# A change to a kernel

A Trainium2 kernel in raw Bass. Each change is traced through the code before it is run; then its result is given, and at the end why.

## The inputs

From the reference program:

~~~python
kernel_name = 'mk_adj_resnorm_d4_adj_r2_b6daa0'
~~~

The reference program's inputs, by name, type and shape:

~~~text
x: float32 [32, 256, 384]
adj: bool [32, 256, 256]
L0_gnn_W: float32 [12, 384, 32]
L0_gnn_b: float32 [32]
L0_gnn_w_src: float32 [12, 32, 1]
L0_gnn_w_dst: float32 [12, 32, 1]
L0_gnn_H_w: float32 [384, 384]
L0_gnn_H_b: float32 [384]
L1_gnn_Wq: float32 [384, 384]
L1_gnn_bq: float32 [384]
L1_gnn_Wk: float32 [384, 384]
L1_gnn_bk: float32 [384]
L1_gnn_Wv: float32 [384, 384]
L1_gnn_bv: float32 [384]
L1_gnn_Wf: float32 [384, 384]
L1_gnn_bf: float32 [384]
L2_gnn_Wq: float32 [384, 384]
L2_gnn_bq: float32 [384]
L2_gnn_Wk: float32 [384, 384]
L2_gnn_bk: float32 [384]
L2_gnn_Wv: float32 [384, 384]
L2_gnn_bv: float32 [384]
L2_gnn_Wf: float32 [384, 384]
L2_gnn_bf: float32 [384]
L3_gnn_Wq: float32 [384, 384]
L3_gnn_bq: float32 [384]
L3_gnn_Wk: float32 [384, 384]
L3_gnn_bk: float32 [384]
L3_gnn_Wv: float32 [384, 384]
L3_gnn_bv: float32 [384]
L3_gnn_Wf: float32 [384, 384]
L3_gnn_bf: float32 [384]
~~~

## The kernel

This version passes the check below. Parts that the changes do not touch are left out, as marked.

~~~python
import concourse.bass as bass
from concourse import mybir
from contextlib import ExitStack
F32 = mybir.dt.float32
F32R = mybir.dt.float32r
BF16 = mybir.dt.bfloat16
U8 = mybir.dt.uint8
ALU = mybir.AluOpType
ACT = mybir.ActivationFunctionType
P = 128
B, N, D = 32, 256, 384
NT = N // P
DC = D // P
HALVES = B // 2
EPS = 1e-5
GAT_HEADS, GAT_DIM = 12, 32
HEADS, HEAD_DIM = 6, 64
LAYERS = 3
NEG = -9000000000000000.0
MASKED_GAT = -1e30
BIG = 3e38
START = 4
def at(per_unit, half, u, n):
    return half * (2 * per_unit) + (u * per_unit + n + START)
def start(eng, *sems):
    for s in sems:
        eng.sem_inc(s, START)
def f32(ap):
    return ap.bitcast(F32)
def every_slot(eng, first, slot):
    last = first + (HALVES - 1)
    slot(None, (first, 0), None)
    slot((first, 0), (first, 1), None)
    with eng.Fori(0, HALVES - 1) as pair:
        half = first + pair
        slot((half, 1), (half + 1, 0), (half, 0))
        slot((half + 1, 0), (half + 1, 1), (half, 1))
    slot((last, 1), None, (last, 0))
    slot(None, None, (last, 1))
def behind(cur, prev, heads, j, lag):
    unit, h = (cur, j - lag) if j >= lag else (prev, j - lag + heads)
    return (*unit, h) if unit else None
def held(eng, sem, value, passed):
    eng.wait_ge(sem, value)
    eng.sem_inc(passed, 1)
def product(pe, out, a, b, first=True, last=True):
    pe.matmul(out, a[1], b[0], start=first, stop=False)
    pe.matmul(out, a[0], b[1], start=False, stop=False)
    return pe.matmul(out, a[0], b[0], start=False, stop=last)
def gat_phase(nc, x, adj, y, w, w_sd, b_row, hb_row, ident_dram, sel_dram, fold_dram):
    STEPS = 9
    GROUPS = GAT_HEADS // 2
    with ExitStack() as ctx:
        def sb(name, shape, dt=F32):
            return ctx.enter_context(nc.sbuf_tensor("g_" + name, shape, dt))
        def sem(name):
            return ctx.enter_context(nc.semaphore("g_" + name))
# ... lines 58 to 89 left out
        mix = sb("mix", [P, NT, D])
        stats = sb("stats", [P, NT, 6])
        mv = sb("mv", [P, NT, 2])
        var = sb("var", [P, NT])
        rstd = sb("rstd", [P, NT])
        out_sb = [sb(f"out{p}", [P, NT, D]) for p in range(2)]
        z_ps = [ctx.enter_context(nc.psum_tensor(f"g_z{i}", [P, NT, N], F32)) for i in range(2)]
        pt_ps = [ctx.enter_context(nc.psum_tensor(f"g_pt{i}", [P, NT, N], F32)) for i in range(2)]
        cx_ps = [ctx.enter_context(nc.psum_tensor(f"g_cx{i}", [P, 512], F32)) for i in range(2)]
        pj_ps = [ctx.enter_context(nc.psum_tensor(f"g_pj{i}", [P, 512], F32)) for i in range(2)]
        passed = sem("passed")
        x_loaded = [sem(f"x_loaded{p}") for p in range(2)]
        stored = [sem(f"stored{p}") for p in range(2)]
# ... lines 103 to 105 left out
        mask_ready, x_share, x_used = sem("mask_ready"), sem("x_share"), sem("x_used")
        pj_made = sem("pj_made")
        pj_hi = sem("pj_hi")
        hi_copied = sem("hi_copied")
        pj_read = sem("pj_read")
        back_made, back_read = sem("back_made"), sem("back_read")
        scores, lrelu, maxed = sem("scores"), sem("lrelu"), sem("maxed")
        exped, inverted = sem("exped"), sem("inverted")
        transposed, pt_hi_done, pt_split = sem("transposed"), sem("pt_hi_done"), sem("pt_split")
        contexts, ctx_read, ctx_bias, ctx_min, ctx_exp, elu_done = (
            sem("contexts"), sem("ctx_read"), sem("ctx_bias"), sem("ctx_min"), sem("ctx_exp"), sem("elu_done"))
        gate_done = sem("gate_done")
        gated, summed, bn, aggr = sem("gated"), sem("summed"), sem("bn"), sem("aggr")
        var_eps, rstd_done, ln_done = sem("var_eps"), sem("rstd_done"), sem("ln_done")
        X, H, TT, SD, G = 0, 2, 4, 6, 7
        PLAN = {0: X, 1: X + 1, 4: H, 5: H + 1, 6: TT, 7: TT + 1, 8: SD, 9: G, 10: G + 1}
        BACK_PLAN = {4: 0, 5: 1}
        BANK = {X: 0, X + 1: 1, H: 2, H + 1: 4, TT: 6, TT + 1: 7, SD: 8, G: 9, G + 1: 10}
        HI_STEPS = {H: 1, H + 1: 2, SD: 3}
        COPY_STEPS = {X: 1, X + 1: 2, TT: 3, TT + 1: 4}
        T_LAG, C_LAG = 2, 4
        def step(half, u, k):
            return at(STEPS, half, u, k)
        def pj_bank(u, k):
            return pj_ps[(u + 1 + BANK[k]) % 2]
# ... lines 131 to 134 left out
        def _(sp):
            def load(half, u):
                s = half * 2 + u
                sp.dma_start(x_sb[u][:, :, :], x[bass.ds(s, 1), :, :].rearrange("o (t p) d -> p (o t) d", p=P)).then_inc(x_loaded[u], 16)
                sp.dma_start(adj_sb[u][:, :, :], adj[bass.ds(s, 1), :, :].rearrange("o (t p) d -> p (o t) d", p=P)).then_inc(x_loaded[u], 16)
            def store(half, u):
                held(sp, ln_done, at(NT, half, u, NT), passed)
                sp.dma_start(y[bass.ds(half * 2 + u, 1), :, :].rearrange("o (t p) d -> p (o t) d", p=P), out_sb[u][:, :, :]).then_inc(stored[u], 16)
            start(sp, *stored)
            load(0, 0)
            for tile, source in ((ident, ident_dram), (sel, sel_dram), (fold, fold_dram), (w_stage, w), (sd_stage, w_sd)):
                sp.dma_start(tile[:], source).then_inc(consts_loaded, 16)
            for tile, row in ((b_sb, b_row), (hb_sb, hb_row)):
                sp.dma_start(tile[:, :], row.partition_broadcast(P)).then_inc(consts_loaded, 16)
            load(0, 1)
            def load_again(half, u):
                held(sp, x_used, at(1, half, u, 1), passed)
                load(half + 1, u)
            load_again(0, 0)
            load_again(0, 1)
            store(0, 0)
            with sp.Fori(0, HALVES - 2) as i:
                load_again(i + 1, 0)
                store(i, 1)
                load_again(i + 1, 1)
                store(i + 1, 0)
            store(HALVES - 2, 1)
            store(HALVES - 1, 0)
            store(HALVES - 1, 1)
            for u in range(2):
                sp.wait_ge(stored[u], 16 * HALVES + START)
        @block.gpsimd
        def _(pool):
            start(pool, mask_ready, x_share, x_used, ctx_bias, summed, rstd_done, var_eps)
            pool.memset(half_neg[:, :], -0.5).then_inc(half_ready, 1)
            for p in range(2):
                pool.memset(f32(h_split[p][:, :, :, :]), 0.0).then_inc(zeros_ready, 1)
            def make_mask(half, u, prev):
                if prev:
                    pool.wait_ge(scores, at(GAT_HEADS, *prev, GAT_HEADS))
                held(pool, x_loaded[u], half * 32 + 32, passed)
                pool.tensor_scalar(mask[u][:, :, :], adj_sb[u][:, :, :], -1.0, -MASKED_GAT, ALU.add, ALU.mult).then_inc(mask_ready, 1)
            def inverse_std(half, u, eps):
                held(pool, aggr, at(NT, half, u, NT), passed)
                pool.tensor_scalar(var[:, :], mv[:, :, 1], eps, None, ALU.add).then_inc(var_eps, 1)
                pool.wait_ge(var_eps, at(1, half, u, 1))
                pool.tensor_tensor(rstd[:, :], var[:, :], half_neg[:, :], ALU.pow).then_inc(rstd_done, 1)
            def add_bias(half, u):
                for t in range(NT):
                    pool.wait_ge(back_read, at(NT, half, u, t + 1))
                    last = pool.tensor_tensor(cx[:, t, :], cx[:, t, :], b_sb[:, :], ALU.add)
                last.then_inc(ctx_bias, 1)
            def total(half, u):
                held(pool, gated, at(1, half, u, 1), passed)
                pool.tensor_tensor(mix[:, :, :], mix[:, :, :], residual[u][:, :, :], ALU.add).then_inc(summed, 1)
            def share_of_x(half, u):
                pool.wait_ge(summed, at(1, half, u, -1))
                held(pool, gate_done, at(NT, half, u, NT), passed)
                pool.tensor_scalar(residual[u][:, :, :], gate[u][:, :, :], -1.0, 3.0, ALU.mult, ALU.add).then_inc(x_share, 1)
                pool.wait_ge(x_share, at(1, half, u, 1))
                pool.tensor_tensor(residual[u][:, :, :], residual[u][:, :, :], x_sb[u][:, :, :], ALU.mult).then_inc(x_used, 1)
            def slot(cur, nxt, prev):
                for j in range(GAT_HEADS):
                    if nxt and j == 2:
                        make_mask(*nxt, prev)
                    if cur and j == 4:
                        share_of_x(*cur)
                    if prev and j == 6:
                        add_bias(*prev)
                    if prev and j == 8:
                        total(*prev)
                    if prev and j == 10:
                        inverse_std(*prev, 4 * EPS)
            pool.wait_ge(half_ready, 1)
            every_slot(pool, 0, slot)
        def parts(u, t):
            g = h_split[u][:, t, :, :].rearrange("p (c b) n -> p c (b n)", b=2)
            firsts = (0, P + 2 * GAT_DIM)
            return [(g[:, :, f:f + GAT_DIM], g[:, :, f + GAT_DIM:f + 2 * GAT_DIM]) for f in firsts]
        @block.scalar
        def _(act):
# ... lines 216 to 221 left out
            def hi_of_step(half, u, k, prev):
                ps = pj_bank(u, k)
                act.wait_ge(pj_made, step(half, u, k) + 1)
                if k == SD:
                    act.activation(sd[u][:, :], ps[:, 0:N], ACT.Identity).then_inc(pj_hi, 1)
                    return
                t = k - H
                act.activation(th[:, t, :], ps[:, 0:D], ACT.Tanh)
                src = ps[:, 0:D].rearrange("p (c b e) -> p c b e", b=2, e=GAT_DIM)
                if prev:
                    act.wait_ge(contexts, at(GAT_HEADS, *prev, GAT_HEADS))
                for b, (hi, _) in enumerate(parts(u, t)):
                    last = act.activation(hi, src[:, :, b, :], ACT.Identity)
                last.then_inc(pj_hi, 1)
            def gate_tanh(half, u, t):
                act.wait_ge(pj_read, step(half, u, G + t) + 1)
                act.activation(gate[u][:, t, :], gate[u][:, t, :], ACT.Tanh, scale=0.5).then_inc(gate_done, 1)
            def slot(cur, nxt, prev):
                for j in range(GAT_HEADS):
                    if cur:
                        act.wait_ge(scores, at(GAT_HEADS, *cur, j + 1))
                        act.wait_ge(exped, at(GAT_HEADS, *cur, j - 2))
                        act.activation(v_sb[:, j % 3], z_ps[j % 2][:, :, :], ACT.Relu, scale=-0.8).then_inc(lrelu, 1)
                    if head := behind(cur, prev, GAT_HEADS, j, 1):
                        half, u, h = head
                        act.wait_ge(maxed, at(GAT_HEADS, half, u, h + 1))
                        act.wait_ge(transposed, at(GAT_HEADS, half, u, h - 3))
                        for t in range(NT):
# ... lines 250 to 259 left out
                    head = behind(cur, prev, GAT_HEADS, j, C_LAG)
                    if head and head[2] % 2 == 1:
                        half, u, h = head
                        c = h // 2
                        act.wait_ge(contexts, at(GAT_HEADS, half, u, h + 1))
                        act.activation(ct[u][:, c, :], cx_ps[c % 2][:, 0:N], ACT.Identity).then_inc(ctx_read, 1)
                    if prev and j == 7:
                        act.wait_ge(ctx_min, at(1, *prev, 1))
                        act.activation(ce[:, :, :], ce[:, :, :], ACT.Exp).then_inc(ctx_exp, 1)
                    if cur and j in (1, 2):
                        gate_tanh(*cur, j - 1)
            every_slot(act, 0, slot)
        @block.vector
        def _(dve):
            start(dve, pj_read, hi_copied, back_read, maxed, inverted, pt_split, ctx_min, elu_done, gated, bn, aggr, ln_done)
            dve.wait_ge(consts_loaded, 7 * 16)
            dve.tensor_copy(ident_bf[:, :], ident[:, :])
            dve.tensor_copy(sel_dst[:, :, :], sel[:, 0, :].unsqueeze(2).to_broadcast([P, GAT_HEADS, P]))
            dve.tensor_copy(sel_src[:, :, :], sel[:, 1, :].unsqueeze(2).to_broadcast([P, GAT_HEADS, N])).then_inc(consts_ready, 1)
            for m in range(2):
                dve.wait_ge(w_hi_done, m + 1)
                dve.tensor_tensor(w_lo[:, m], w_stage[:, m], f32(w_hi[:, m]), ALU.subtract).then_inc(w_split, 1)
            dve.wait_ge(w_hi_done, 3)
            dve.tensor_tensor(sd_lo[:, :, :], sd_stage[:, :, :], f32(sd_hi[:, :, :]), ALU.subtract).then_inc(w_split, 1)
            def lo_of_step(half, u, k):
                ps = pj_bank(u, k)
                if k in (G, G + 1):
                    t = k - G
                    dve.wait_ge(pj_made, step(half, u, k) + 1)
                    dve.wait_ge(x_used, at(1, half, u, -1))
                    dve.wait_ge(gated, at(1, half, u, -1))
                    dve.tensor_tensor(gate[u][:, t, :], ps[:, 0:D], hb_sb[:, :], ALU.add).then_inc(pj_read, 1)
                    return
                if k in COPY_STEPS:
                    hi, lo, first = (xt_hi, xt_lo, X) if k < H else (tt_hi, tt_lo, TT)
                    cols = slice((k - first) * P, (k - first + 1) * P)
                    src = ps[:, 0:D].rearrange("p (c n) -> p c n", c=DC)
                    dve.wait_ge(pj_made, step(half, u, k) + 1)
                    dve.tensor_copy(hi[:, :, cols], src).then_inc(hi_copied, 1)
                    dve.wait_ge(hi_copied, at(len(COPY_STEPS), half, u, COPY_STEPS[k]))
                    dve.tensor_tensor(lo[:, :, cols], src, f32(hi[:, :, cols]), ALU.subtract).then_inc(pj_read, 1)
                    return
                dve.wait_ge(pj_hi, at(len(HI_STEPS), half, u, HI_STEPS[k]))
                if k in (H, H + 1):
                    src = ps[:, 0:D].rearrange("p (c b e) -> p c b e", b=2, e=GAT_DIM)
                    for b, (hi, lo) in enumerate(parts(u, k - H)):
                        last = dve.tensor_tensor(lo, src[:, :, b, :], f32(hi), ALU.subtract)
                    last.then_inc(pj_read, 1)
                elif k == SD:
                    for q in (1, 3):
                        rows = slice(32 * q, 32 * q + 32)
                        last = dve.tensor_tensor(sd[u][rows, :], ps[rows, 0:N], f32(sd[u][rows, :]), ALU.subtract)
                    last.then_inc(pj_read, 1)
# ... lines 313 to 315 left out
            def divide(half, u, t):
                dve.wait_ge(inverted, at(1, half, u, 1))
                dve.wait_ge(back_made, at(NT, half, u, t + 1))
                dve.tensor_tensor(cx[:, t, :].rearrange("p (h e) -> p h e", e=GAT_DIM),
                                  back_bank(u)[:, 0:D].rearrange("p (h e) -> p h e", e=GAT_DIM),
                                  recs[:, u, :, t].unsqueeze(2).to_broadcast([P, GAT_HEADS, GAT_DIM]), ALU.mult).then_inc(back_read, 1)
            def elu_argument(half, u):
                dve.wait_ge(ctx_bias, at(1, half, u, 1))
                dve.tensor_scalar(ce[:, :, :], cx[:, :, :], 0.0, None, ALU.min).then_inc(ctx_min, 1)
            def elu_and_gate(half, u):
                dve.wait_ge(ctx_exp, at(1, half, u, 1))
                dve.scalar_tensor_tensor(cx[:, :, :], ce[:, :, :], -1.0, cx[:, :, :], ALU.add, ALU.max).then_inc(elu_done, 1)
                dve.wait_ge(elu_done, at(1, half, u, 1))
                dve.scalar_tensor_tensor(mix[:, :, :], gate[u][:, :, :], 1.0, cx[:, :, :], ALU.add, ALU.mult).then_inc(gated, 1)
            def statistics(half, u):
                dve.wait_ge(summed, at(1, half, u, 1))
                for t in range(NT):
                    dve.bn_stats(stats[:, t, :], mix[:, t, :]).then_inc(bn, 1)
                for t in range(NT):
                    held(dve, bn, at(NT, half, u, t + 1), passed)
                    dve.bn_aggr(mv[:, t, :], stats[:, t, :]).then_inc(aggr, 1)
            def layer_norm(half, u):
                dve.wait_ge(stored[u], half * 16 + START)
                dve.wait_ge(rstd_done, at(1, half, u, 1))
                for t in range(NT):
                    dve.tensor_scalar(out_sb[u][:, t, :], mix[:, t, :], mv[:, t, 0:1], rstd[:, t:t + 1], ALU.subtract, ALU.mult).then_inc(ln_done, 1)
            def slot(cur, nxt, prev):
                for j in range(GAT_HEADS):
                    if cur:
                        held(dve, lrelu, at(GAT_HEADS, *cur, j + 1), passed)
                        for t in range(NT):
                            last = dve.tensor_tensor_reduce(
                                out=v_sb[:, j % 3, t, :], in0=z_ps[j % 2][:, t, :], in1=v_sb[:, j % 3, t, :], scale=-1.0,
                                scalar=BIG, op0=ALU.add, op1=ALU.min, accum_out=nmax[:, cur[1], j, t:t + 1])
                        last.then_inc(maxed, 1)
                    if prev and j - 1 in BACK_PLAN:
                        divide(*prev, BACK_PLAN[j - 1])
                    if nxt and j in PLAN:
                        lo_of_step(*nxt, PLAN[j])
                    if head := behind(cur, prev, GAT_HEADS, j, T_LAG):
                        half, u, h = head
                        dve.wait_ge(pt_hi_done, at(GAT_HEADS, half, u, h + 1))
                        dve.tensor_tensor(pt_lo[:, h % 3], pt_ps[h % 2][:, :, :], f32(pt_hi[:, h % 3]), ALU.subtract).then_inc(pt_split, 1)
                    if prev and j == 2:
                        invert(*prev)
                    if prev and j == 7:
                        elu_argument(*prev)
                    if prev and j == 8:
                        elu_and_gate(*prev)
                    if prev and j == 10:
                        statistics(*prev)
                    if prev and j == 11:
                        layer_norm(*prev)
            every_slot(dve, 0, slot)
        @block.tensor
        def _(pe):
            start(pe, pj_made, back_made, scores, transposed, contexts)
            def make_step(half, u, k):
                ps = pj_bank(u, k)
                n = step(half, u, k)
                pe.wait_ge(pj_read, n if k in (H, H + 1, TT, SD) else n - 1)
                if k == TT + 1:
                    pe.wait_ge(back_read, at(NT, half, u, -NT))
                if k in (X, X + 1):
                    t = k - X
                    pe.wait_ge(x_loaded[u], half * 32 + 32)
                    for c in range(DC):
                        last = pe.transpose(ps[:, c * P:(c + 1) * P], x_sb[u][:, t, c * P:(c + 1) * P], ident[:, :])
                elif k in (H, H + 1, G, G + 1):
                    m = 0 if k in (H, H + 1) else 1
                    t = k - (H, G)[m]
                    rows = slice(t * P, (t + 1) * P)
                    for c in range(DC):
                        last = product(pe, ps[:, 0:D], (xt_hi[:, c, rows], xt_lo[:, c, rows]), (w_hi[:, m, c, :], w_lo[:, m, c, :]),
                                       first=c == 0, last=c == DC - 1)
                elif k in (TT, TT + 1):
                    t = k - TT
                    for c in range(DC):
                        last = pe.transpose(ps[:, c * P:(c + 1) * P], th[:, t, c * P:(c + 1) * P], ident[:, :])
                else:
                    for c in range(DC):
                        last = product(pe, ps[:, 0:N], (sd_hi[:, c, :], sd_lo[:, c, :]), (tt_hi[:, c, :], tt_lo[:, c, :]),
                                       first=c == 0, last=c == DC - 1)
                last.then_inc(pj_made, 1)
            def make_back(half, u, t, cur, nxt):
                if t == 0:
                    pe.wait_ge(ctx_read, at(GROUPS, half, u, GROUPS))
                    pe.wait_ge(pj_read, step(*nxt, H) if nxt else step(*(cur or (half, u)), STEPS))
                else:
                    pe.wait_ge(back_read, at(NT, half, u, t))
                for c in range(GROUPS):
                    last = pe.matmul(back_bank(u)[:, c * 2 * GAT_DIM:(c + 1) * 2 * GAT_DIM], ct[u][:, c, t * P:(t + 1) * P], fold[:, :], start=True, stop=True)
                last.then_inc(back_made, 1)
            def slot(cur, nxt, prev):
                for j in range(GAT_HEADS):
                    if cur:
                        half, u = cur
                        if j == 0:
                            pe.wait_ge(pj_read, step(half, u, SD) + 1)
                            pe.wait_ge(mask_ready, at(1, half, u, 1))
                        pe.wait_ge(maxed, at(GAT_HEADS, half, u, j - 1))
                        for t in range(NT):
                            z = z_ps[j % 2][:, t, :]
                            pe.matmul(z, sel_dst[:, j, :], sd[u][:, :], start=True, stop=False)
                            pe.matmul(z, sd[u][:, t * P:(t + 1) * P], sel_src[:, j, :], start=False, stop=False)
                            last = pe.matmul(z, ident_bf[:, :], mask[u][:, t, :], start=False, stop=True)
                        last.then_inc(scores, 1)
                    if nxt and j in PLAN:
                        make_step(*nxt, PLAN[j])
                    if head := behind(cur, prev, GAT_HEADS, j, T_LAG):
                        half, u, h = head
                        pe.wait_ge(exped, at(GAT_HEADS, half, u, h + 1))
                        pe.wait_ge(pt_split, at(GAT_HEADS, half, u, h - 1))
                        for t in range(NT):
                            for kt in range(NT):
                                last = pe.transpose(pt_ps[h % 2][:, kt, t * P:(t + 1) * P], exps[:, h % 4, t, kt * P:(kt + 1) * P], ident[:, :])
                        last.then_inc(transposed, 1)
                    if head := behind(cur, prev, GAT_HEADS, j, C_LAG):
                        half, u, h = head
                        c = h // 2
                        pe.wait_ge(pt_split, at(GAT_HEADS, half, u, h + 1))
                        if h % 2 == 0:
                            pe.wait_ge(ctx_read, at(GROUPS, half, u, c - 1))
                        for kt in range(NT):
                            for part in (pt_lo, pt_hi):
                                last = pe.matmul(cx_ps[c % 2][:, 0:N], h_split[u][:, kt, h, :], part[:, h % 3, kt, :],
                                                 start=h % 2 == 0 and kt == 0 and part is pt_lo,
                                                 stop=h % 2 == 1 and kt == NT - 1 and part is pt_hi)
                        last.then_inc(contexts, 1)
                    if prev and j in BACK_PLAN:
                        make_back(*prev, BACK_PLAN[j], cur, nxt)
# ... lines 447 to 450 left out
def attention_phase(nc, y, adj, w, b_col, b_row, ident_dram):
    STEPS = 7
    Q, K, V, O = range(4)
    with ExitStack() as ctx:
        def sb(name, shape, dt=F32):
            return ctx.enter_context(nc.sbuf_tensor("a_" + name, shape, dt))
        def sem(name):
            return ctx.enter_context(nc.semaphore("a_" + name))
# ... lines 459 to 481 left out
        mix = sb("mix", [P, NT, D])
        stats = sb("stats", [P, NT, 6])
        mv = sb("mv", [P, NT, 2])
        var = sb("var", [P, NT])
        rstd = sb("rstd", [P, NT])
        out_sb = [sb(f"out{p}", [P, NT, D]) for p in range(2)]
        s_ps = [ctx.enter_context(nc.psum_tensor(f"a_s{i}", [P, NT, N], F32)) for i in range(2)]
        pt_ps = [ctx.enter_context(nc.psum_tensor(f"a_pt{i}", [P, NT, N], F32)) for i in range(2)]
        cx_ps = [ctx.enter_context(nc.psum_tensor(f"a_cx{i}", [P, 512], F32)) for i in range(2)]
        pj_ps = [ctx.enter_context(nc.psum_tensor(f"a_pj{i}", [P, 512], F32)) for i in range(2)]
        passed = sem("passed")
        x_loaded = [sem(f"x_loaded{p}") for p in range(2)]
        stored = [sem(f"stored{p}") for p in range(2)]
# ... lines 495 to 497 left out
        mask_ready, x_biased = sem("mask_ready"), sem("x_biased")
        pj_made = sem("pj_made")
        pj_hi = sem("pj_hi")
        pj_read = sem("pj_read")
        back_made, back_read = sem("back_made"), sem("back_read")
        v_hi_done, v_split = sem("v_hi_done"), sem("v_split")
        scores, maxed, exped = sem("scores"), sem("maxed"), sem("exped")
        inverted, normed = sem("inverted"), sem("normed")
        transposed, pt_hi_done, pt_split = sem("transposed"), sem("pt_hi_done"), sem("pt_split")
        contexts, ct_hi_done, ct_split = sem("contexts"), sem("ct_hi_done"), sem("ct_split")
        bn, aggr, var_eps, rstd_done, ln_done = sem("bn"), sem("aggr"), sem("var_eps"), sem("rstd_done"), sem("ln_done")
        X, C, VS = 0, 2, 5
        HI_STEPS = VS
        BACK_AT = VS
        PLAN = {0: X, 2: C + 1, 3: C + 2, 5: VS + 1}
        LATE_PLAN = {0: X + 1, 1: C, 4: VS}
        BACK_PLAN, LATE_BACK_PLAN = {4: 1}, {3: 0}
        T_LAG, C_LAG = 2, 3
        W_DMAS = 3 * 16
        def step(half, u, k):
            return at(STEPS, half, u, k)
        def pj_bank(u, k):
            return pj_ps[(u + 1 + k) % 2]
# ... lines 521 to 527 left out
        def layers(eng, begin, slot):
            with eng.Fori(0, LAYERS) as layer:
                begin(layer)
                every_slot(eng, layer * HALVES, slot)
        @block.sync
        def _(sp):
# ... lines 534 to 569 left out
                layer_samples(layer, True)
            layer_samples(LAYERS - 1, False)
            for u in range(2):
                sp.wait_ge(stored[u], 16 * HALVES * LAYERS + START)
        @block.gpsimd
        def _(pool):
            start(pool, mask_ready, x_biased, v_split, rstd_done, var_eps)
            pool.memset(half_neg[:, :], -0.5).then_inc(half_ready, 1)
            for p in range(2):
                pool.memset(f32(v_hi[p][:, :, :, :]), 0.0).then_inc(zeros_ready, 1)
                pool.memset(f32(v_lo[p][:, :, :, :]), 0.0).then_inc(zeros_ready, 1)
            pool.wait_ge(half_ready, 1)
            pool.wait_ge(zeros_ready, 4)
            def make_mask(half, u):
                held(pool, x_loaded[u], half * 32 + 32, passed)
                pool.tensor_scalar(mask[u][:, :, :], adj_sb[u][:, :, :], -1.0, -NEG * HEAD_DIM ** 0.5, ALU.add, ALU.mult).then_inc(mask_ready, 1)
            def add_output_bias(half, u):
                pool.wait_ge(pj_made, step(half, u, C))
                pool.wait_ge(back_read, at(NT, half, u, -NT))
                for t in range(NT):
                    last = pool.tensor_tensor(residual[u][:, t, :], x_sb[u][:, t, :], br[:, 1, :], ALU.add)
                last.then_inc(x_biased, 1)
            def low_v(half, u, t):
                pool.wait_ge(v_hi_done, at(NT, half, u, t + 1))
                src = v[:, t, :].rearrange("p (h two d) -> p h two d", two=2, d=HEAD_DIM)
                for s in range(2):
                    hi, lo = (x[u][:, t, s::2, s * HEAD_DIM:(s + 1) * HEAD_DIM] for x in (v_hi, v_lo))
                    last = pool.tensor_tensor(lo, src[:, :, s, :], f32(hi), ALU.subtract)
                last.then_inc(v_split, 1)
            def inverse_std(half, u, eps):
                held(pool, aggr, at(NT, half, u, NT), passed)
                pool.tensor_scalar(var[:, :], mv[:, :, 1], eps, None, ALU.add).then_inc(var_eps, 1)
                pool.wait_ge(var_eps, at(1, half, u, 1))
                pool.tensor_tensor(rstd[:, :], var[:, :], half_neg[:, :], ALU.pow).then_inc(rstd_done, 1)
            def begin(layer):
                pool.wait_ge(b_ready, layer + 1)
            def slot(cur, nxt, prev):
                for j in range(HEADS):
                    if nxt and j == 0:
                        make_mask(*nxt)
                    if nxt and j == 5:
                        add_output_bias(*nxt)
                        for t in range(NT):
                            low_v(*nxt, t)
                    if prev and j == 4:
                        inverse_std(*prev, EPS)
            layers(pool, begin, slot)
        @block.scalar
        def _(act):
            start(act, pj_hi, v_hi_done, exped, pt_hi_done, ct_hi_done)
            def hi_of_step(half, u, k):
                ps = pj_bank(u, k)
                if k >= VS:
                    t = k - VS
                    act.wait_ge(pj_read, step(half, u, k) + 1)
                    src = v[:, t, :].rearrange("p (h two d) -> p h two d", two=2, d=HEAD_DIM)
                    for s in range(2):
                        last = act.activation(v_hi[u][:, t, s::2, s * HEAD_DIM:(s + 1) * HEAD_DIM], src[:, :, s, :], ACT.Identity)
                    last.then_inc(v_hi_done, 1)
                    return
                act.wait_ge(pj_made, step(half, u, k) + 1)
                if k < C:
                    cols = slice((k - X) * P, (k - X + 1) * P)
                    act.activation(xt_hi[:, :, cols], ps[:, 0:D].rearrange("p (c n) -> p c n", c=DC), ACT.Identity).then_inc(pj_hi, 1)
                else:
                    c = k - C
                    for m in (Q, K):
                        last = act.activation(qk_hi[u][:, c, m, :], ps[:, m * N:(m + 1) * N], ACT.Identity, bias=bc[:, m, c:c + 1])
                    last.then_inc(pj_hi, 1)
# ... lines 639 to 645 left out
            def slot(cur, nxt, prev):
                for j in range(HEADS):
                    if nxt and j - 1 in LATE_PLAN:
                        hi_of_step(*nxt, LATE_PLAN[j - 1])
                    if cur:
                        half, u = cur
                        i = (HEADS * u + j) % 4
                        act.wait_ge(maxed, at(HEADS, half, u, j + 1))
                        act.wait_ge(transposed, at(HEADS, half, u, max(j - 3, -1)))
                        for t in range(NT):
                            last = act.activation(probs[:, i, t, :], logits[:, j % 2, t, :], ACT.Exp, scale=-1.0,
                                                  bias=nmax[:, u, j, t:t + 1], accum_out=sums[:, u, j, t:t + 1])
                        last.then_inc(exped, 1)
                    if nxt and j in PLAN:
                        hi_of_step(*nxt, PLAN[j])
                    if head := behind(cur, prev, HEADS, j, T_LAG):
                        half, u, h = head
                        act.wait_ge(transposed, at(HEADS, half, u, h + 1))
                        act.wait_ge(contexts, at(HEADS, half, u, h - 1))
                        act.activation(pt_hi[:, h % 2], pt_ps[h % 2][:, :, :], ACT.Identity).then_inc(pt_hi_done, 1)
                    head = behind(cur, prev, HEADS, j, C_LAG)
                    if head and head[2] % 2 == 1:
                        half, u, h = head
                        c = h // 2
                        act.wait_ge(contexts, at(HEADS, half, u, h + 1))
                        act.wait_ge(back_made, at(NT, half, u, 0))
                        act.activation(ct_hi[:, c, :], cx_ps[(3 * u + c) % 2][:, 0:N], ACT.Identity).then_inc(ct_hi_done, 1)
            layers(act, begin, slot)
        @block.vector
        def _(dve):
            start(dve, pj_read, back_read, maxed, inverted, normed, pt_split, ct_split, bn, aggr, ln_done)
            def lo_of_step(half, u, k):
                ps = pj_bank(u, k)
                if k >= VS:
                    t = k - VS
                    dve.wait_ge(pj_made, step(half, u, k) + 1)
                    dve.wait_ge(v_split, at(NT, half, u, 0))
                    dve.tensor_tensor(v[:, t, :], ps[:, 0:D], br[:, 0, :], ALU.add).then_inc(pj_read, 1)
                    return
                dve.wait_ge(pj_hi, at(HI_STEPS, half, u, k + 1))
                if k < C:
                    cols = slice((k - X) * P, (k - X + 1) * P)
                    dve.tensor_tensor(xt_lo[:, :, cols], ps[:, 0:D].rearrange("p (c n) -> p c n", c=DC), f32(xt_hi[:, :, cols]), ALU.subtract).then_inc(pj_read, 1)
                else:
                    c = k - C
                    for m in (Q, K):
                        last = dve.scalar_tensor_tensor(qk_lo[u][:, c, m, :], ps[:, m * N:(m + 1) * N], bc[:, m, c:c + 1],
                                                        f32(qk_hi[u][:, c, m, :]), ALU.add, ALU.subtract)
                    last.then_inc(pj_read, 1)
            def normalise(half, u, h):
# ... lines 696 to 698 left out
                for t in range(NT):
                    last = dve.tensor_scalar(probs[:, (HEADS * u + h) % 4, t, :], probs[:, (HEADS * u + h) % 4, t, :], recs[:, u, h, t:t + 1], None, ALU.mult)
                last.then_inc(normed, 1)
            def begin(layer):
                dve.wait_ge(w_loaded, layer * W_DMAS + W_DMAS)
                dve.wait_ge(x_biased, layer * B + START)
                dve.wait_ge(pj_hi, layer * (HI_STEPS * B) + START)
                dve.tensor_copy(bc[:, :, :], bc_stage[:, :, :])
                dve.tensor_copy(br[:, :, :], br_stage[:, :, :]).then_inc(b_ready, 1)
                dve.wait_ge(b_ready, layer + 1)
                for m in range(4):
                    dve.wait_ge(w_hi_done, layer * 4 + m + 1)
                    dve.tensor_tensor(w_lo[:, m], w_stage[:, m], f32(w_hi[:, m]), ALU.subtract).then_inc(w_split, 1)
            def add_back(half, u, t):
                dve.wait_ge(x_biased, at(1, half, u, 1))
                dve.wait_ge(back_made, at(NT, half, u, t + 1))
                dve.tensor_tensor(mix[:, t, :], back_bank(u, t)[:, 0:D], residual[u][:, t, :], ALU.add).then_inc(back_read, 1)
            def statistics(half, u):
                for t in range(NT):
                    dve.wait_ge(back_read, at(NT, half, u, t + 1))
                    dve.bn_stats(stats[:, t, :], mix[:, t, :]).then_inc(bn, 1)
                for t in range(NT):
                    held(dve, bn, at(NT, half, u, t + 1), passed)
                    dve.bn_aggr(mv[:, t, :], stats[:, t, :]).then_inc(aggr, 1)
            def layer_norm(half, u):
                dve.wait_ge(stored[u], half * 16 + START)
                dve.wait_ge(rstd_done, at(1, half, u, 1))
                for t in range(NT):
                    dve.tensor_scalar(out_sb[u][:, t, :], mix[:, t, :], mv[:, t, 0:1], rstd[:, t:t + 1], ALU.subtract, ALU.mult).then_inc(ln_done, 1)
            def slot(cur, nxt, prev):
                for j in range(HEADS):
                    if cur:
                        half, u = cur
                        if j == 0:
                            dve.wait_ge(mask_ready, at(1, half, u, 1))
                        dve.wait_ge(scores, at(HEADS, half, u, j + 1))
                        held(dve, exped, at(HEADS, half, u, j - 1), passed)
# ... lines 736 to 750 left out
                    if head := behind(cur, prev, HEADS, j, T_LAG):
                        half, u, h = head
                        dve.wait_ge(pt_hi_done, at(HEADS, half, u, h + 1))
                        dve.tensor_tensor(pt_lo[:, h % 2], pt_ps[h % 2][:, :, :], f32(pt_hi[:, h % 2]), ALU.subtract).then_inc(pt_split, 1)
                    head = behind(cur, prev, HEADS, j, C_LAG)
                    if head and head[2] % 2 == 1:
                        half, u, h = head
                        c = h // 2
                        dve.wait_ge(ct_hi_done, at(DC, half, u, c + 1))
                        dve.tensor_tensor(ct_lo[:, c, :], cx_ps[(3 * u + c) % 2][:, 0:N], f32(ct_hi[:, c, :]), ALU.subtract).then_inc(ct_split, 1)
                    if prev and j == 4:
                        statistics(*prev)
                    if prev and j == 5:
                        layer_norm(*prev)
            layers(dve, begin, slot)
        @block.tensor
        def _(pe):
            def make_step(half, u, k):
                ps = pj_bank(u, k)
                n = step(half, u, k)
                pe.wait_ge(pj_read, n if k == C else n - 1)
                if k in (BACK_AT, BACK_AT + 1):
                    pe.wait_ge(back_read, at(NT, half, u, k - BACK_AT - 3))
                if k < C:
                    t = k - X
                    pe.wait_ge(x_loaded[u], half * 32 + 32)
                    for c in range(DC):
                        last = pe.transpose(ps[:, c * P:(c + 1) * P], x_sb[u][:, t, c * P:(c + 1) * P], ident[:, :])
                elif k < VS:
                    cols = slice((k - C) * P, (k - C + 1) * P)
                    for m in (Q, K):
                        for c in range(DC):
                            last = product(pe, ps[:, m * N:(m + 1) * N], (w_hi[:, m, c, cols], w_lo[:, m, c, cols]), (xt_hi[:, c, :], xt_lo[:, c, :]),
                                           first=c == 0, last=c == DC - 1)
                else:
                    rows = slice((k - VS) * P, (k - VS + 1) * P)
                    for c in range(DC):
                        last = product(pe, ps[:, 0:D], (xt_hi[:, c, rows], xt_lo[:, c, rows]), (w_hi[:, V, c, :], w_lo[:, V, c, :]),
                                       first=c == 0, last=c == DC - 1)
                last.then_inc(pj_made, 1)
# ... lines 791 to 855 left out
def kernel(**inputs):
# ... lines 857 to 873 left out
    arrays = {
# ... lines 875 to 878 left out
        "gat_b": np.tile(a["L0_gnn_b"], GAT_HEADS),
# ... lines 880 to 885 left out
        "fold": np.kron(np.eye(2), np.tile(np.eye(GAT_DIM), (2, 1))).astype(np.float32),
# ... lines 887 to 889 left out
    drams = [nc.dram_tensor(n, v.shape, mybir.dt.from_np(v.dtype), kind="ExternalInput").ap() for n, v in arrays.items()]
    y = nc.dram_tensor("y", (B, N, D), F32, kind="ExternalOutput").ap()
# ... lines 892 to 894 left out
~~~

## The check

Each version is built for the chip and then run in the instruction-level simulator with its race detector on. The run must end, and the outputs must be finite and agree with the reference within bounds. A version can fail by a data race, a semaphore race, a deadlock, NaN or inf, wrong values, a read of memory that it has not written, or a refusal by the build. The simulator fills memory that was never written with NaN and refuses most reads of bytes that still belong to an earlier tile.

## Change 1, to the kernel above

~~~diff
--- before.py
+++ after.py
@@ -117,10 +117,13 @@
         gate_done = sem("gate_done")
         gated, summed, bn, aggr = sem("gated"), sem("summed"), sem("bn"), sem("aggr")
         var_eps, rstd_done, ln_done = sem("var_eps"), sem("rstd_done"), sem("ln_done")
-        X, H, TT, SD, G = 0, 2, 4, 6, 7
-        PLAN = {0: X, 1: X + 1, 4: H, 5: H + 1, 6: TT, 7: TT + 1, 8: SD, 9: G, 10: G + 1}
+        X, H, TT, G, SD, LAST = 0, 2, 4, 6, 7, 8
+        ALL = tuple(range(DC))
+        PE_PLAN = {0: [(X, ALL)], 1: [(X + 1, ALL)], 2: [(H, (0,))], 3: [(H, (1,))], 4: [(H, (2,))], 5: [(H + 1, (0, 1))], 6: [(H + 1, (2,))],
+                   7: [(TT, ALL)], 8: [(TT + 1, ALL), (G, (0,))], 9: [(G, (1, 2))], 10: [(SD, ALL)], 11: [(LAST, ALL)]}
+        PLAN = {j: k for j, made in PE_PLAN.items() for k, chunks in made if DC - 1 in chunks}
         BACK_PLAN = {4: 0, 5: 1}
-        BANK = {X: 0, X + 1: 1, H: 2, H + 1: 4, TT: 6, TT + 1: 7, SD: 8, G: 9, G + 1: 10}
+        BANK = {X: 0, X + 1: 1, H: 2, H + 1: 4, TT: 6, TT + 1: 7, G: 8, SD: 9, LAST: 10}
         HI_STEPS = {H: 1, H + 1: 2, SD: 3}
         COPY_STEPS = {X: 1, X + 1: 2, TT: 3, TT + 1: 4}
         T_LAG, C_LAG = 2, 4
@@ -165,7 +168,7 @@
                 sp.wait_ge(stored[u], 16 * HALVES + START)
         @block.gpsimd
         def _(pool):
-            start(pool, mask_ready, x_share, x_used, ctx_bias, summed, rstd_done, var_eps)
+            start(pool, mask_ready, x_share, x_used, ctx_bias, summed, rstd_done, var_eps, ln_done)
             pool.memset(half_neg[:, :], -0.5).then_inc(half_ready, 1)
             for p in range(2):
                 pool.memset(f32(h_split[p][:, :, :, :]), 0.0).then_inc(zeros_ready, 1)
@@ -193,6 +196,11 @@
                 pool.tensor_scalar(residual[u][:, :, :], gate[u][:, :, :], -1.0, 3.0, ALU.mult, ALU.add).then_inc(x_share, 1)
                 pool.wait_ge(x_share, at(1, half, u, 1))
                 pool.tensor_tensor(residual[u][:, :, :], residual[u][:, :, :], x_sb[u][:, :, :], ALU.mult).then_inc(x_used, 1)
+            def layer_norm(half, u):
+                pool.wait_ge(stored[u], half * 16 + START)
+                held(pool, rstd_done, at(1, half, u, 1), passed)
+                for t in range(NT):
+                    pool.tensor_scalar(out_sb[u][:, t, :], mix[:, t, :], mv[:, t, 0:1], rstd[:, t:t + 1], ALU.subtract, ALU.mult).then_inc(ln_done, 1)
             def slot(cur, nxt, prev):
                 for j in range(GAT_HEADS):
                     if nxt and j == 2:
@@ -201,10 +209,11 @@
                         share_of_x(*cur)
                     if prev and j == 6:
                         add_bias(*prev)
-                    if prev and j == 8:
+                    if prev and j == 9:
                         total(*prev)
-                    if prev and j == 10:
+                    if prev and j == 11:
                         inverse_std(*prev, 4 * EPS)
+                        layer_norm(*prev)
             pool.wait_ge(half_ready, 1)
             every_slot(pool, 0, slot)
         def parts(u, t):
@@ -234,7 +243,7 @@
                     last = act.activation(hi, src[:, :, b, :], ACT.Identity)
                 last.then_inc(pj_hi, 1)
             def gate_tanh(half, u, t):
-                act.wait_ge(pj_read, step(half, u, G + t) + 1)
+                act.wait_ge(pj_read, step(half, u, (G, LAST)[t]) + 1)
                 act.activation(gate[u][:, t, :], gate[u][:, t, :], ACT.Tanh, scale=0.5).then_inc(gate_done, 1)
             def slot(cur, nxt, prev):
                 for j in range(GAT_HEADS):
@@ -263,7 +272,7 @@
                         c = h // 2
                         act.wait_ge(contexts, at(GAT_HEADS, half, u, h + 1))
                         act.activation(ct[u][:, c, :], cx_ps[c % 2][:, 0:N], ACT.Identity).then_inc(ctx_read, 1)
-                    if prev and j == 7:
+                    if prev and j == 8:
                         act.wait_ge(ctx_min, at(1, *prev, 1))
                         act.activation(ce[:, :, :], ce[:, :, :], ACT.Exp).then_inc(ctx_exp, 1)
                     if cur and j in (1, 2):
@@ -271,7 +280,7 @@
             every_slot(act, 0, slot)
         @block.vector
         def _(dve):
-            start(dve, pj_read, hi_copied, back_read, maxed, inverted, pt_split, ctx_min, elu_done, gated, bn, aggr, ln_done)
+            start(dve, pj_read, hi_copied, back_read, maxed, inverted, pt_split, ctx_min, elu_done, gated, bn, aggr)
             dve.wait_ge(consts_loaded, 7 * 16)
             dve.tensor_copy(ident_bf[:, :], ident[:, :])
             dve.tensor_copy(sel_dst[:, :, :], sel[:, 0, :].unsqueeze(2).to_broadcast([P, GAT_HEADS, P]))
@@ -283,8 +292,8 @@
             dve.tensor_tensor(sd_lo[:, :, :], sd_stage[:, :, :], f32(sd_hi[:, :, :]), ALU.subtract).then_inc(w_split, 1)
             def lo_of_step(half, u, k):
                 ps = pj_bank(u, k)
-                if k in (G, G + 1):
-                    t = k - G
+                if k in (G, LAST):
+                    t = 0 if k == G else 1
                     dve.wait_ge(pj_made, step(half, u, k) + 1)
                     dve.wait_ge(x_used, at(1, half, u, -1))
                     dve.wait_ge(gated, at(1, half, u, -1))
@@ -326,6 +335,7 @@
                 dve.wait_ge(ctx_exp, at(1, half, u, 1))
                 dve.scalar_tensor_tensor(cx[:, :, :], ce[:, :, :], -1.0, cx[:, :, :], ALU.add, ALU.max).then_inc(elu_done, 1)
                 dve.wait_ge(elu_done, at(1, half, u, 1))
+                dve.wait_ge(ln_done, at(NT, half, u, 0))
                 dve.scalar_tensor_tensor(mix[:, :, :], gate[u][:, :, :], 1.0, cx[:, :, :], ALU.add, ALU.mult).then_inc(gated, 1)
             def statistics(half, u):
                 dve.wait_ge(summed, at(1, half, u, 1))
@@ -334,11 +344,6 @@
                 for t in range(NT):
                     held(dve, bn, at(NT, half, u, t + 1), passed)
                     dve.bn_aggr(mv[:, t, :], stats[:, t, :]).then_inc(aggr, 1)
-            def layer_norm(half, u):
-                dve.wait_ge(stored[u], half * 16 + START)
-                dve.wait_ge(rstd_done, at(1, half, u, 1))
-                for t in range(NT):
-                    dve.tensor_scalar(out_sb[u][:, t, :], mix[:, t, :], mv[:, t, 0:1], rstd[:, t:t + 1], ALU.subtract, ALU.mult).then_inc(ln_done, 1)
             def slot(cur, nxt, prev):
                 for j in range(GAT_HEADS):
                     if cur:
@@ -360,43 +365,43 @@
                         invert(*prev)
                     if prev and j == 7:
                         elu_argument(*prev)
-                    if prev and j == 8:
+                    if prev and j == 9:
                         elu_and_gate(*prev)
-                    if prev and j == 10:
+                    if prev and j == 11:
                         statistics(*prev)
-                    if prev and j == 11:
-                        layer_norm(*prev)
             every_slot(dve, 0, slot)
         @block.tensor
         def _(pe):
             start(pe, pj_made, back_made, scores, transposed, contexts)
-            def make_step(half, u, k):
+            def make_step(half, u, k, chunks):
                 ps = pj_bank(u, k)
                 n = step(half, u, k)
-                pe.wait_ge(pj_read, n if k in (H, H + 1, TT, SD) else n - 1)
-                if k == TT + 1:
-                    pe.wait_ge(back_read, at(NT, half, u, -NT))
+                if chunks[0] == 0:
+                    pe.wait_ge(pj_read, n if k in (H, H + 1, TT) else n - 1)
+                    if k == TT + 1:
+                        pe.wait_ge(back_read, at(NT, half, u, -NT))
                 if k in (X, X + 1):
                     t = k - X
                     pe.wait_ge(x_loaded[u], half * 32 + 32)
-                    for c in range(DC):
+                    for c in chunks:
                         last = pe.transpose(ps[:, c * P:(c + 1) * P], x_sb[u][:, t, c * P:(c + 1) * P], ident[:, :])
-                elif k in (H, H + 1, G, G + 1):
+                elif k in (H, H + 1, G, LAST):
                     m = 0 if k in (H, H + 1) else 1
-                    t = k - (H, G)[m]
+                    t = 0 if k in (H, G) else 1
                     rows = slice(t * P, (t + 1) * P)
-                    for c in range(DC):
+                    for c in chunks:
                         last = product(pe, ps[:, 0:D], (xt_hi[:, c, rows], xt_lo[:, c, rows]), (w_hi[:, m, c, :], w_lo[:, m, c, :]),
                                        first=c == 0, last=c == DC - 1)
                 elif k in (TT, TT + 1):
                     t = k - TT
-                    for c in range(DC):
+                    for c in chunks:
                         last = pe.transpose(ps[:, c * P:(c + 1) * P], th[:, t, c * P:(c + 1) * P], ident[:, :])
                 else:
-                    for c in range(DC):
+                    for c in chunks:
                         last = product(pe, ps[:, 0:N], (sd_hi[:, c, :], sd_lo[:, c, :]), (tt_hi[:, c, :], tt_lo[:, c, :]),
                                        first=c == 0, last=c == DC - 1)
-                last.then_inc(pj_made, 1)
+                if DC - 1 in chunks:
+                    last.then_inc(pj_made, 1)
             def make_back(half, u, t, cur, nxt):
                 if t == 0:
                     pe.wait_ge(ctx_read, at(GROUPS, half, u, GROUPS))
@@ -420,8 +425,8 @@
                             pe.matmul(z, sd[u][:, t * P:(t + 1) * P], sel_src[:, j, :], start=False, stop=False)
                             last = pe.matmul(z, ident_bf[:, :], mask[u][:, t, :], start=False, stop=True)
                         last.then_inc(scores, 1)
-                    if nxt and j in PLAN:
-                        make_step(*nxt, PLAN[j])
+                    for k, chunks in PE_PLAN[j] if nxt else ():
+                        make_step(*nxt, k, chunks)
                     if head := behind(cur, prev, GAT_HEADS, j, T_LAG):
                         half, u, h = head
                         pe.wait_ge(exped, at(GAT_HEADS, half, u, h + 1))
@@ -573,7 +578,7 @@
                 sp.wait_ge(stored[u], 16 * HALVES * LAYERS + START)
         @block.gpsimd
         def _(pool):
-            start(pool, mask_ready, x_biased, v_split, rstd_done, var_eps)
+            start(pool, mask_ready, x_biased, v_split, rstd_done, var_eps, ln_done)
             pool.memset(half_neg[:, :], -0.5).then_inc(half_ready, 1)
             for p in range(2):
                 pool.memset(f32(v_hi[p][:, :, :, :]), 0.0).then_inc(zeros_ready, 1)
@@ -601,6 +606,11 @@
                 pool.tensor_scalar(var[:, :], mv[:, :, 1], eps, None, ALU.add).then_inc(var_eps, 1)
                 pool.wait_ge(var_eps, at(1, half, u, 1))
                 pool.tensor_tensor(rstd[:, :], var[:, :], half_neg[:, :], ALU.pow).then_inc(rstd_done, 1)
+            def layer_norm(half, u):
+                pool.wait_ge(stored[u], half * 16 + START)
+                held(pool, rstd_done, at(1, half, u, 1), passed)
+                for t in range(NT):
+                    pool.tensor_scalar(out_sb[u][:, t, :], mix[:, t, :], mv[:, t, 0:1], rstd[:, t:t + 1], ALU.subtract, ALU.mult).then_inc(ln_done, 1)
             def begin(layer):
                 pool.wait_ge(b_ready, layer + 1)
             def slot(cur, nxt, prev):
@@ -613,6 +623,7 @@
                             low_v(*nxt, t)
                     if prev and j == 4:
                         inverse_std(*prev, EPS)
+                        layer_norm(*prev)
             layers(pool, begin, slot)
         @block.scalar
         def _(act):
@@ -656,7 +667,7 @@
                             last = act.activation(probs[:, i, t, :], logits[:, j % 2, t, :], ACT.Exp, scale=-1.0,
                                                   bias=nmax[:, u, j, t:t + 1], accum_out=sums[:, u, j, t:t + 1])
                         last.then_inc(exped, 1)
-                    if nxt and j in PLAN:
+                    if nxt and j in PLAN and PLAN[j] < VS:
                         hi_of_step(*nxt, PLAN[j])
                     if head := behind(cur, prev, HEADS, j, T_LAG):
                         half, u, h = head
@@ -670,10 +681,12 @@
                         act.wait_ge(contexts, at(HEADS, half, u, h + 1))
                         act.wait_ge(back_made, at(NT, half, u, 0))
                         act.activation(ct_hi[:, c, :], cx_ps[(3 * u + c) % 2][:, 0:N], ACT.Identity).then_inc(ct_hi_done, 1)
+                    if nxt and j in PLAN and PLAN[j] >= VS:
+                        hi_of_step(*nxt, PLAN[j])
             layers(act, begin, slot)
         @block.vector
         def _(dve):
-            start(dve, pj_read, back_read, maxed, inverted, normed, pt_split, ct_split, bn, aggr, ln_done)
+            start(dve, pj_read, back_read, maxed, inverted, normed, pt_split, ct_split, bn, aggr)
             def lo_of_step(half, u, k):
                 ps = pj_bank(u, k)
                 if k >= VS:
@@ -711,6 +724,7 @@
                     dve.tensor_tensor(w_lo[:, m], w_stage[:, m], f32(w_hi[:, m]), ALU.subtract).then_inc(w_split, 1)
             def add_back(half, u, t):
                 dve.wait_ge(x_biased, at(1, half, u, 1))
+                dve.wait_ge(ln_done, at(NT, half, u, 0))
                 dve.wait_ge(back_made, at(NT, half, u, t + 1))
                 dve.tensor_tensor(mix[:, t, :], back_bank(u, t)[:, 0:D], residual[u][:, t, :], ALU.add).then_inc(back_read, 1)
             def statistics(half, u):
@@ -720,11 +734,6 @@
                 for t in range(NT):
                     held(dve, bn, at(NT, half, u, t + 1), passed)
                     dve.bn_aggr(mv[:, t, :], stats[:, t, :]).then_inc(aggr, 1)
-            def layer_norm(half, u):
-                dve.wait_ge(stored[u], half * 16 + START)
-                dve.wait_ge(rstd_done, at(1, half, u, 1))
-                for t in range(NT):
-                    dve.tensor_scalar(out_sb[u][:, t, :], mix[:, t, :], mv[:, t, 0:1], rstd[:, t:t + 1], ALU.subtract, ALU.mult).then_inc(ln_done, 1)
             def slot(cur, nxt, prev):
                 for j in range(HEADS):
                     if cur:
@@ -760,8 +769,6 @@
                         dve.tensor_tensor(ct_lo[:, c, :], cx_ps[(3 * u + c) % 2][:, 0:N], f32(ct_hi[:, c, :]), ALU.subtract).then_inc(ct_split, 1)
                     if prev and j == 4:
                         statistics(*prev)
-                    if prev and j == 5:
-                        layer_norm(*prev)
             layers(dve, begin, slot)
         @block.tensor
         def _(pe):
~~~

### Trace

**Step 1. Hunks in order.**
- GAT plan: steps reordered to `X, H, TT, G, SD, LAST = 0, 2, 4, 6, 7, 8`; new `PE_PLAN`, derived `PLAN`, new `BANK`. Touches the `pj_ps` banks and the meaning of `pj_made`/`pj_read`.
- GAT gpsimd: `ln_done` started here; `layer_norm` moved here (`out_sb`, `mix`, `mv`, `rstd`, `stored`); `total` 8→9, `inverse_std` 10→11.
- GAT scalar: `gate_tanh` waits on `(G, LAST)[t]`; `Exp` of `ce` 7→8.
- GAT vector: `ln_done` start dropped; `lo_of_step` tests `(G, LAST)`; `elu_and_gate` gains a wait on `ln_done`; `layer_norm` removed; `elu_and_gate` 8→9, `statistics` 10→11.
- GAT tensor: `make_step` takes `chunks`; waits only at chunk 0; increments only with the last chunk.
- Attention: `layer_norm` to gpsimd; `VS` steps of `PLAN` later in the scalar slot; `add_back` waits on `ln_done`.

**Step 2. The derived plan.** `PLAN = {j: k ... if DC - 1 in chunks}` with `DC` = 3 keeps entries that hold chunk 2: 0:X, 1:X+1, 4:H, 6:H+1, 7:TT, 8:TT+1, 9:G, 10:SD, 11:LAST. At j = 8 the `(G, (0,))` entry is filtered out, so no key is overwritten. There are nine steps, equal to `STEPS`.

**Step 3. Projection banks: can a split group be overwritten?** The relative bank parities are X 0, X+1 1, H 0, H+1 0, TT 0, TT+1 1, G 0, SD 1, LAST 0.
- H waits `pj_read` for n = step 2, so X and X+1 are both read. H+1 and TT also wait n.
- TT+1 waits n-1 (step 5): steps 0 to 3 are read, and its bank was last used by X+1.
- G waits step 6 less one: TT, index 4, is read, and it holds G's bank.
- SD waits step 7 less one: TT+1 is read, which also means `tt_hi` and `tt_lo` are complete.
- LAST waits 8 less one: G is read.
- The next unit's X has the opposite parity from LAST, because `u` changes. It waits until index 7, SD, is read. X+1 then waits for LAST.

The open accumulation of H spans j = 2 to 4, interleaved with matmuls into `z_ps`, `pt_ps` and `cx_ps`. Each of those is 2 KiB per partition, its own bank. The Trainium skill's PSUM page says `first_mm` clears written bits only in the bank being written, so H's partial sum survives. `back_bank` is in the left-out lines, so its interleaving with the open H group cannot be judged here.

**Step 4. Moved layer norm: who orders `mix`, `mv` and `rstd`?** `ln_done` starts on gpsimd at 4 and rises by 2 per unit. `store` waits `at(NT, half, u, NT)`, 6 for unit 0. The next `elu_and_gate` waits `at(NT, half, u, 0)`, which demands every earlier unit's norm before `mix` is rewritten. `mv` follows through `gated`, `summed` and `statistics`. `rstd` is awaited through `held(pool, rstd_done, ...)`. All operands are SBUF, legal for gpsimd. These accesses are ordered.

**Step 5. Moved waits on the vector queue: does `lo_of_step` for G still find its `gated` value?** It has
`dve.wait_ge(gated, at(1, half, u, -1))`
and the sole printed increment of `gated` after its start is in `elu_and_gate`, on the same vector stream:
`dve.scalar_tensor_tensor(mix[:, :, :], ...).then_inc(gated, 1)`.
In the vector `slot`, within one j, the order is: the `maxed` work, `divide`, `lo_of_step(*nxt, PLAN[j])`, the `pt_lo` work, then `invert`, `elu_argument`, `elu_and_gate`, `statistics`.

Formerly `elu_and_gate` stood at j = 8 and G at j = 9, so the increment came first. Now both stand at j = 9, and `lo_of_step` comes first.

By trips of `every_slot`:
- First slot, nxt = unit 0 (half 0, u 0): the wait is 0 + (0 - 1 + 4) = 3. `gated` is 4 from `start`; it passes.
- Second slot, cur = unit 0, nxt = unit 1: the wait is 0 + (1 - 1 + 4) = 4. `gated` is 4; it passes.
- Third slot, first loop trip, half = 0: `slot((half, 1), (half + 1, 0), (half, 0))`, so nxt = (1, 0), prev = (0, 0). The wait is 1*2 + (0 - 1 + 4) = 5. `gated` is still 4, because no earlier slot had a prev. The increment to 5 belongs to `elu_and_gate(0, 0)`, later in the same j = 9 pass.

**Step 6. Could anything else raise `gated` or let the vector engine pass?** `gated` is started in the vector `start(...)` list only, and gpsimd `total` merely waits on it. A wait on an engine's own stream holds the instructions behind it, so `elu_and_gate(0, 0)` is never reached. The other wait of that step, `x_used` at 5, is met by `share_of_x` of unit 0 at j = 4 in the second slot, so the block is on `gated` alone.

The consequences spread. Gpsimd stops in `total(0, 0)` at j = 9. Vector gives no further `maxed`, so scalar and tensor stop, and sync stops at the store of unit 0, awaiting `ln_done` 6. Every later middle trip has the same shape: nxt is unit m and the wait needs m-1 increments, the last of which belongs to prev = m-2. The last slots, with nxt None, have no such wait but are unreachable.

**Step 7. Does anything fail before that point?** In the first two slots there is no prev, so no moved layer norm, `total` or `Exp` runs. What runs anew there is the chunked projection of step 3, which is ordered. `gate_tanh` for t = 1 waits for LAST's read, which is written to `gate[u][:, 1, :]` at j = 11 of the preceding slot. In the third slot before j = 9, `elu_argument` at j = 7 precedes the `Exp` at j = 8, and `ctx_min` orders them. Nothing printed fails earlier.

**Step 8. Attention, briefly.** `add_back` waits `ln_done` for all earlier units before rewriting `mix`; gpsimd performs that norm at j = 4 of the prior unit's slot. The deferred `VS` work on scalar follows the `pt_hi` work of the same j. This phase follows the GAT phase and cannot matter if the latter stops.

**Step 9. Weighing.** The vector engine's wait for `gated` 5 in the third slot precedes, on its own queue, the instruction that gives it. This is certain on every schedule and needs no left-out line. No race is found ahead of it. The forecast is a deadlock in the GAT phase, in the first trip of the pair loop.

Verdict before the run: it deadlocks (chance of passing: 2 in 100).

### Result

The version deadlocked.

~~~text
DeadlockException: Deadlock detected!
simulate(): machine quiescent with 26 timeline(s) still parked — deadlock:
  core 0 I-1369: parked on SemWait { wait: SyncWait { sync_type: semaphore, id: 135, ant_name: Some("g_gated"), wait_mode: sem_ge_reg, wait_value: None, wait_reg: Some("DVE_tmp_1365") }, receive_overhead_ns: 7 }
  core 0 I-226: parked on SemWait { wait: SyncWait { sync_type: semaphore, id: 135, ant_name: Some("g_gated"), wait_mode: sem_ge_reg, wait_value: None, wait_reg: Some("Pool_tmp_223") }, receive_overhead_ns: 8 }
  core 0 I-2445: parked on SemWait { wait: SyncWait { sync_type: semaphore, id: 117, ant_name: Some("g_pj_read"), wait_mode: sem_ge_reg, wait_value: None, wait_reg: Some("PE_tmp_2442") }, receive_overhead_ns: 29 }
[cut]
~~~

## Trying a fix

Step 5 found this fault. In the message, I-1369 is parked on `g_gated` through `DVE_tmp_1365`, the wait in `lo_of_step` for `G`; I-226 (`Pool_tmp_223`) fits `total`, and I-2445 on `g_pj_read` the tensor engine behind them. The rest is cut. The repair must put `elu_and_gate` ahead of that wait.

~~~diff
--- before.py
+++ after.py
@@ -356,4 +356,6 @@
                     if prev and j - 1 in BACK_PLAN:
                         divide(*prev, BACK_PLAN[j - 1])
+                    if prev and j == 9:
+                        elu_and_gate(*prev)
                     if nxt and j in PLAN:
                         lo_of_step(*nxt, PLAN[j])
@@ -366,6 +368,4 @@
                     if prev and j == 7:
                         elu_argument(*prev)
-                    if prev and j == 9:
-                        elu_and_gate(*prev)
                     if prev and j == 11:
                         statistics(*prev)
~~~

`elu_and_gate` stays at j = 9, but now raises `gated` before `lo_of_step` asks for it. Its waits on other engines are met earlier: `ctx_exp` comes from j = 8 on scalar, and `ln_done` from j = 11 of the previous slot on gpsimd. No count or space changes. The risk is a second fault in code never reached so far: the moved layer norms, or the attention phase with its left-out lines. The printed orders there look closed, so a pass is likely. Chance of passing: 87 in 100.

The patched version passed the check.

The pass confirms the repair and, in the simulator, the moved layer norms and the attention phase; no hunk was tested alone, and the patched version was not run on a chip. The patch cures the fault: `elu_and_gate` stays at j = 9, `gated` is raised before the wait, and no wait is added or dropped. It gives up no part of the change.

## Why change 1 failed

In one in-order stream, a wait cannot be met if the count it asks for needs an increment that stands behind it. The rule follows from the code; the Trainium skill's TensorE page calls the vector queue strict FIFO, so a chip would hang as well (not run). Before the change, `elu_and_gate` at j = 8 and G at j = 9 kept the increment first.

The trace in hindsight. The forecast was right, and step 5 decided it.

Step 6 has two false statements. "The other wait of that step, `x_used`" miscounts: G has three waits, `pj_made` among them. "Vector gives no further `maxed`, so scalar and tensor stop" misplaces the tensor stop: head 9's `maxed` precedes the block, and scores at j = 11 need only ten, so tensor reaches LAST and parks there on `pj_read`. Scalar does stop for want of `maxed`.

In step 3, "its bank was last used by X+1" holds only among the projection steps: the printed `back_read` wait before TT+1 points to `make_back` as a likely user of that bank in between, where there is a prev. Step 3 also says that the interleaving of `back_bank` with the open H group cannot be judged; that is false. H closes at j = 4 in `make_step`, ahead of `make_back` in the same j. Among the projection steps, the group that is open across a `make_back` is H+1, at j = 5. Whether it shares the bank rests on the left-out lines of `back_bank`, and the patched version's pass settles that for the simulator only.

To carry over. When a producer or a consumer of a semaphore is moved within one engine's stream, check which comes first in that stream, also within one loop index. Then compute the awaited value for the first trips, up to the first that needs an increment beyond the starting value.
